# A change to a kernel

A Trainium2 kernel in raw Bass. Each change is traced through the code before it is run; then its result is given, and at the end why.

## The inputs

From the reference program:

~~~python
kernel_name = 'mk_seq_postln_d2_jaxref_r8_99eb1a'
~~~

The reference program's inputs, by name, type and shape:

~~~text
L0_attn_x: float32 [2, 1024, 128]
L0_attn_Wq: float32 [512, 128]
L0_attn_Wk: float32 [512, 128]
L0_attn_Wv: float32 [1024, 128]
L0_attn_Wg: float32 [1024, 128]
L0_attn_Wo: float32 [128, 1024]
L0_attn_gn_weight: float32 [1024]
L0_attn_gn_bias: float32 [1024]
L0_ffn_norm1_w: float32 [128]
L0_ffn_norm2_w: float32 [128]
L0_ffn_Wq: float32 [128, 128]
L0_ffn_Wdkv: float32 [64, 128]
L0_ffn_Wuk: float32 [128, 64]
L0_ffn_Wuv: float32 [128, 64]
L0_ffn_Wo: float32 [128, 128]
L0_ffn_ln_g: float32 [64]
L0_ffn_ln_b: float32 [64]
L0_ffn_gate_w: float32 [4, 128]
L0_ffn_gate_b: float32 [4]
L0_ffn_W1: float32 [4, 512, 128]
L0_ffn_b1: float32 [4, 512]
L0_ffn_W2: float32 [4, 128, 512]
L0_ffn_b2: float32 [4, 128]
L1_attn_Wq: float32 [128, 128]
L1_attn_bq: float32 [128]
L1_attn_Wk: float32 [128, 128]
L1_attn_bk: float32 [128]
L1_attn_Wv: float32 [128, 128]
L1_attn_bv: float32 [128]
L1_attn_Wo: float32 [128, 128]
L1_ffn_weight: float32 [128, 128]
~~~

## The kernel

This version passes the check below. Parts that the changes do not touch are left out, as marked.

~~~python
from contextlib import ExitStack
from itertools import accumulate
import concourse.bass as bass
from concourse import mybir
import numpy as np
F32 = mybir.dt.float32
BF16 = mybir.dt.bfloat16
I32 = mybir.dt.int32
U32 = mybir.dt.uint32
ALU = mybir.AluOpType
ACT = mybir.ActivationFunctionType
AX = mybir.AxisListType
P = 128
B, T = 2, 1024
NT = T // P
NTILE = B * NT
RH, RD, RV = 8, 64, 128
AH, AD = 16, 8
HG = 4
NG = AH // HG
NS = 3
VW = 32
KV = 64
# ... lines 24 to 26 left out
HALF = 64
Q_OF, K_OF = (0, 0, 0, 1, 1, 1, 2), (0, 1, 2, 0, 1, 2, 0)
NPROD = len(Q_OF)
SROWS = NPROD * AD
# ... lines 31 to 35 left out
QSCALE = AD ** -0.5
C = 512
QT = C // P
MAXIMA = HG * QT
O_LAG, N_LAG, Y_LAG = 2, 4, 6
SORTED = NT + NE - 1
# ... lines 42 to 83 left out
        step = HALF * k + lane[:, None] + 1
# ... lines 85 to 145 left out
        self.tensor, self.words, self.at, self.most = tensor, words, 0, 0
    def tile(self, *shape, dtype=F32, rows=P):
        n = int(np.prod(shape))
        words = n if dtype != BF16 else (n + 1) // 2
        a = self.tensor[0:rows, self.at:self.at + words]
        self.at += words
        self.most = max(self.most, self.at)
        assert self.at <= self.words, (self.at, self.words)
        if dtype != F32:
            a = a.bitcast(dtype)
        if len(shape) == 1:
            return a
        names = " ".join("abcde"[:len(shape)])
        sizes = {k: s for k, s in zip("abcde", shape)}
        return a.rearrange(f"p ({names}) -> p {names}", **sizes)
def build(nc, d, out, phases=5):
    ctx = ExitStack()
    with ctx:
        words = 52000
        A = Arena(ctx.enter_context(nc.sbuf_tensor("arena", [P, words], F32)), words)
        PS = ctx.enter_context(nc.psum_tensor("banks", [P, 8, 512], F32))
        def sem(name):
            return ctx.enter_context(nc.semaphore(name))
        def bank(b):
            return PS[:, b, :]
# ... lines 171 to 175 left out
        ys_dram = [nc.dram_tensor(f"expert_rows_{b}", [T + SORTED * P, P], F32, kind="Internal").ap() for b in range(B)]
        X = A.tile(NTILE, P)
        ident = A.tile(P)
# ... lines 179 to 181 left out
        mv = A.tile(NTILE, 2)
        newt = A.tile(2, 16)
        rstd = A.tile(16)
        epst = A.tile(2)
        sq = A.tile(P)
        xss, xrr, shift = A.tile(NTILE), A.tile(NTILE), A.tile(NTILE)
# ... lines 188 to 213 left out
        A.at = common_end
# ... lines 215 to 222 left out
        V = A.tile(B, NT, AH, VW)
# ... lines 224 to 231 left out
        kq = [[A.tile(C) for _ in range(2)] for _ in range(2)]
# ... lines 233 to 235 left out
        lat = osb[:, 0, :].rearrange("p (t e) -> p t e", e=KV)
        latT = [On[0:KV, 4 * c:4 * c + 4, :].rearrange("p t e -> p (t e)") for c in range(2)]
        lvar, lrs, ltmp = A.tile(NT), A.tile(NT), A.tile(NT)
        at = A.at
        A.at = turned_at
        hn_, hT = [A.tile(4, P) for _ in range(2)], [A.tile(C) for _ in range(2)]
# ... lines 242 to 247 stand in the diff
        norms, lnp = A.tile(2), A.tile(2, rows=KV)
        lst, lmv = A.tile(NT, 6), A.tile(NT, 2)
        latent_end = A.at
        wout = A.tile(P)
        table_at = A.at
# ... lines 253 to 258 stand in the diff
        h2T = A.tile(T)
# ... lines 260 to 265 stand in the diff
        assert A.at <= latent_end
        A.at = pick_at
        b1, gateb, steps = A.tile(NE * EM), A.tile(NE), A.tile(NT + SORTED + 1)
# ... lines 269 to 280 left out
        dve_step, pool_step, act_step = sem("dve_step"), sem("pool_step"), sem("act_step")
# ... lines 282 to 299 left out
        load2, x_ready, x_squared = sem("load_latent"), sem("x_ready"), sem("x_squared")
        counts = {}
        def chain(eng, s):
            def link(ins):
                counts[s.name] = counts.get(s.name, 0) + 1
                ins.then_inc(s, 1)
                eng.wait_ge(s, counts[s.name])
            return link
# ... lines 308 to 310 left out
        def rsqrt(eng, link, y, v, tmp):
            link(eng.tensor_scalar(y.bitcast(I32), v.bitcast(I32), -0.5, RSQRT_SEED, ALU.mult, ALU.add))
            for k in range(3):
                link(eng.scalar_tensor_tensor(out=tmp, in0=y, scalar=-0.5, in1=y, op0=ALU.mult, op1=ALU.mult))
                link(eng.tensor_tensor(tmp, tmp, v, ALU.mult))
                ins = eng.scalar_tensor_tensor(out=y, in0=tmp, scalar=1.5, in1=y, op0=ALU.add, op1=ALU.mult)
                if k < 2:
                    link(ins)
            return ins
        def root_of(eng, link, y, v, tmp):
            link(eng.tensor_tensor(y, v, epst[:, 1:2].to_broadcast(list(v.shape)), ALU.pow))
            link(eng.tensor_tensor(tmp, y, y, ALU.mult))
            link(eng.tensor_tensor(tmp, tmp, v, ALU.mult))
            link(eng.tensor_scalar(tmp, tmp, -0.5, 1.5, ALU.mult, ALU.add))
            return eng.tensor_tensor(y, y, tmp, ALU.mult)
# ... lines 326 to 336 left out
        def layer_norm(dve, link, eps, lo=0, hi=NTILE):
            v_ = nc.vector
            link(v_.tensor_scalar(rstd[:, lo:hi], mv[:, lo:hi, 1], eps, None, ALU.add))
            link(rsqrt(v_, link, newt[:, 1, lo:hi], rstd[:, lo:hi], newt[:, 0, lo:hi]))
            for i in range(lo, hi):
                ins = v_.tensor_scalar(X[:, i, :], X[:, i, :], mv[:, i, 0:1], newt[:, 1, i:i + 1],
                                       ALU.subtract, ALU.mult)
            return ins
        def squares_of_x(act, link, b):
            act.wait_ge(x_ready, b + 1)
            for i in range(b * NT, (b + 1) * NT):
                ins = nc.scalar.activation(sq, X[:, i, :], ACT.Square, accum_out=xss[:, i:i + 1])
                if i % NT < NT - 1:
                    link(ins)
                else:
                    ins.then_inc(x_squared, 1)
                    act.wait_ge(x_squared, b + 1)
# ... lines 354 to 596 left out
        def _(act):
# ... lines 598 to 604 left out
            for n in range(NTILE + 2):
# ... lines 606 to 630 left out
                if 0 <= i < NTILE:
                    act.wait_ge(g_done, i + 1)
                    ready(act, u_ready, i)
                    s_.activation(sig.rearrange("p s t -> p (s t)"), pair(0), ACT.Silu).then_inc(g_silu, 1)
                if n == NT + 3:
                    squares_of_x(act, link, 0)
            barrier(act, 1)
        load_gate, load_picks = sem("load_gate"), sem("load_picks")
# ... lines 639 to 644 stand in the diff
        KINDS = ("normed", "turned", "turned_copied", "q_made", "lat_made", "lat_normed", "lat_turned",
                 "lat_copied", "k_made", "v_made", "v_kept", "q_rot_done", "q_full", "q_part0", "q_rem",
                 "q_part1", "q_part2", "k_rot_done", "k_full", "k_part0", "k_rem", "k_part1", "k_part2")
        pj = {k: sem("p_" + k) for k in KINDS}
        part_stored = [[sem(f"{w}_parts_stored_{c}") for c in range(2)] for w in "qk"]
        PART_DMAS = (3, 3)
# ... lines 651 to 655 left out
        ring_full, ring_dve, ring_act = sem("ring_full"), sem("ring_used_by_dve"), sem("ring_used_by_act")
# ... lines 657 to 664 left out
        BLOCKS = 2 * B * NG
# ... lines 666 to 669 left out
        LOAD_AT = {7: (0, 3), 10: (1, 4), 11: (9, 12)}
        LEADS = (12, 12)
# ... lines 672 to 677 left out
        NU = len(us)
# ... lines 679 to 691 left out
        def experts_of(b):
            z = first_unit(2 * NG * (b + 1)) + 1 + Y_LAG
            one, two = 2 * b, 2 * b + 1
            pace, tile, end = ((4, 12, 17), (2, 15, 24))[b]
            at = [(-7, ("square", (b, 0))), (-6, ("square", (b, 1))), (0, ("square", (b, 2))), (1, ("square", (b, 3))),
# ... lines 697 to 699 left out
            for i in range(SORTED + 1):
                step = tile + min(i, SORTED - 1) // pace
                at += [(step, ("h", (b, i)))] * (i < SORTED) + [(step, ("y", (b, i - 1)))] * (i > 0)
                at += [(step + 1, ("put", (b, i - 1)))] * (i > 0)
# ... lines 704 to 712 stand in the diff
                scans.setdefault(scanned(u), []).append(u)
            for m in range(MS):
                end = first_unit(m + 1)
                after.setdefault(scanned(end - 1) + 1, []).extend([("M", m), ("split", m)])
                after.setdefault(end + 1 + O_LAG, []).append(("O", m))
                if m // 2 % NG == NG - 1:
# ... lines 719 to 724 stand in the diff
            for step, e in ((-10, ("L", 0)), (-10, ("L", 1)), (-9, ("W", 0)), (-8, ("T", 0)), (-7, ("T", 1)),
                            (-6, ("P", 0)), (-5, ("P", 1)), (-4, ("R", 0)), (-3, ("R", 1)),
                            (0, ("L", 2)), (2, ("Ta", 2)), (3, ("P", 2)), (4, ("R", 2))):
# ... lines 728 to 734 stand in the diff
                        seq.append(("S", (s, x)))
                    seq += pairs[x * len(pairs) // 2:(x + 1) * len(pairs) // 2]
                    if 0 < s <= NU:
# ... lines 738 to 745 stand in the diff
        by_act = list(accumulate(int(e[0] in BY_ACT or e[0] in BY_BOTH) for e in ring))
        def emptied(eng, r):
            if ring[r][0] not in BY_ACT:
                eng.wait_ge(ring_dve, by_dve[r])
            if ring[r][0] in BY_ACT or ring[r][0] in BY_BOTH:
                eng.wait_ge(ring_act, by_act[r])
# ... lines 752 to 758 stand in the diff
            return slice(i * P, (i + 1) * P)
        def attention():
            def ring_bank(r):
                return RING[r % len(RING)]
            @block.sync
            def _(sp):
                def store_parts(l, b):
                    for c in range(2):
                        cols = slice(c * C, (c + 1) * C)
# ... lines 768 to 821 left out
                def fetch_rows(b):
                    sp.wait_ge(ys_put[b], 16 * SORTED)
                    sp.wait_ge(x_summed, 2 * b)
                    rows = ys_dram[b][0:T].rearrange("(t p) o -> p t o", p=P)
# ... lines 826 to 839 left out
                store_parts(0, 0)
                for n in range(NG):
# ... lines 842 to 848 stand in the diff
                load_picks_of(0)
                for t, name in ((wqkv, "a_wqkv"), (bqk, "a_bqk")):
                    sp.dma_start(t, d[name]).then_inc(load4, 16)
                sp.dma_start(bv, d["a_bv"].to_broadcast([P, P])).then_inc(load4, 16)
# ... lines 853 to 858 stand in the diff
                load_all(8)
                load_all(9)
# ... lines 861 to 871 left out
                sp.dma_start(tw, d["t_w"]).then_inc(load5, 16)
            @block.gpsimd
# ... lines 874 to 883 stand in the diff
                        ready(pool, mrow[k % 2], PARTS * 16 * (k // 2))
                        link(g_.tensor_copy(part[0], nm1))
                        link(g_.tensor_tensor(nm2, nm1, part[0], ALU.subtract))
                        link(g_.tensor_copy(part[1], nm2))
                        g_.tensor_tensor(part[2], nm2, part[1], ALU.subtract).then_inc(m_split, 1)
# ... lines 889 to 891 left out
                        for i in range(PARTS):
                            rows = Qs[n % NS][SROWS + i:SROWS + i + HALF + 1:HALF, c].rearrange("r x (j q) -> r (x j) q", q=P)
# ... lines 894 to 899 stand in the diff
                        g_.tensor_tensor(hn[:, :, 0:P], U[:, t, :], spread(xrr[:, t], NT, P), ALU.mult) \
                          .then_inc(e_normed, 1)
                    elif kind == "sort":
                        pool.wait_ge(e_placed, k + 1)
                        pool.wait_ge(xs_cleared, 16 * B)
                        for t in range(NT):
                            g_.indirect_dma_start(xs_dram[k], bass.IndirectOffsetOnAxis(slot_i[:, t:t + 1], 0),
                                                  hn[:, t, :], None).then_inc(e_sorted[k], 16)
# ... lines 908 to 924 left out
                    elif kind == "root":
                        t = slice(k * NT, (k + 1) * NT)
                        pool.wait_ge(x_statted, 2 * (k + 1))
# ... lines 928 to 943 stand in the diff
                        parted(pool, "k_part1", k)
                        g_.tensor_tensor(parts[1][k % 2][:, 2, :], rem[1][k % 2], parts[1][k % 2][:, 1, :],
                                         ALU.subtract).then_inc(pj["k_part2"], 1)
                pool.wait_ge(load5, 16)
                g_.memset(ones, 1.0).then_inc(t_ones, 1)
# ... lines 949 to 955 stand in the diff
                for kind, k in order():
                    if kind in RINGED:
                        r = place[kind, k]
                        bk = bank(ring_bank(r))
                        if r >= len(RING):
                            emptied(pe, r - len(RING))
                    if kind == "A":
# ... lines 963 to 976 left out
                        first = ring_bank(r)
                        qc, qo = qt // QT, qt % QT * P
                        for par in range(2):
                            rows = slice(HALF * par, HALF * par + SROWS)
# ... lines 981 to 984 left out
                        for z, (one, two) in enumerate(terms):
                            for par in range(2):
# ... lines 987 to 992 stand in the diff
                        nc.tensor.transpose(bk[0:MAXIMA, 0:P], mx[k % 2][:, 0, :], ident).then_inc(ring_full, 1)
                    elif kind == "S":
# ... lines 995 to 1014 left out
                        for z in range(2 * diag):
                            for par in range(2):
                                rows = slice(HALF * par, HALF * (par + 1))
# ... lines 1018 to 1021 left out
                    elif kind == "V":
                        u, x = k
                        m, kt = us[u]
                        n, c = divmod(m, 2)
                        b, g = divmod(n % (B * NG), NG)
                        if x == 0:
# ... lines 1028 to 1033 stand in the diff
                        o = max(lo - c * C, x * C // 2)
                        end = (x + 1) * C // 2
                        for h in range(HG if o < end else 0):
# ... lines 1037 to 1123 left out
                        nc.tensor.matmul(bk, wqkv[:, "qk".index(kind), :], hT1[k % 2], start=True, stop=True) \
# ... lines 1125 to 1149 left out
            def _(act):
                link = chain(act, act_step)
                s_ = nc.scalar
                for kind, k in order():
# ... lines 1154 to 1168 left out
                    elif kind == "V":
                        u, x = k
                        m, kt = us[u]
                        if x == 1 and kt == tiles(m) - 1:
                            act.wait_ge(av_done, u + 1)
                            if m >= 2:
                                act.wait_ge(ring_full, place["O", m - 2] + 1)
                            s_.activation(osb[:, m % 2, :], bank(AV_BANK), ACT.Copy).then_inc(o_copied, 1)
                    elif kind == "square":
                        b, q = k
                        taken(act, "Y", (b, q // 2))
                        for i in range(b * NT + 2 * q, b * NT + 2 * q + 2):
                            ins = s_.activation(sq, U[:, i, :], ACT.Square, accum_out=xss[:, i:i + 1])
                            if i % 2 == 0:
# ... lines 1183 to 1188 stand in the diff
                        ready(act, m_split, k)
                        s_.activation(nm1, bank(ring_bank(r))[0:MAXIMA, 0:P], ACT.Copy, scale=-1.0).then_inc(ring_act, 1)
                    elif kind == "H":
                        r = place[kind, k]
                        act.wait_ge(ring_full, r + 1)
                        act.wait_ge(load_gate, 64)
                        s_.activation(h2T[:, k[1] * C:(k[1] + 1) * C], bank(ring_bank(r)), ACT.Copy,
                                      scale=enorm[:, 1:2]).then_inc(ring_act, 1)
                    elif kind == "x":
# ... lines 1198 to 1201 left out
                        s_.activation(hsT[:, g * C:g * C + w], bank(ring_bank(r))[:, 0:w], ACT.Copy,
                                      scale=enorm[:, 1:2]).then_inc(ring_act, 1)
                    elif kind == "h":
                        b, i = k
                        r = place[kind, k]
                        act.wait_ge(ring_full, r + 1)
                        act.wait_ge(e_biased, b + 1)
                        for z in range(EM // 2):
                            cols = slice(z * P, (z + 1) * P)
                            ins = s_.activation(hid[i % 2][:, cols], bank(ring_bank(r))[:, cols], ACT.Relu,
                                                bias=b1_of[:, i, z:z + 1])
                        ins.then_inc(ring_act, 1)
# ... lines 1214 to 1229 stand in the diff
                        r = place[kind, k]
                        act.wait_ge(ring_full, r + 1)
                        s_.activation(t_xT[:, QT * k:QT * (k + 1), :], bank(ring_bank(r)).rearrange("p (t o) -> p t o", t=QT),
                                      ACT.Copy).then_inc(ring_act, 1)
                    elif kind in ("L", "R") and k >= B:
                        act.wait_ge(x2_shift if kind == "L" else t_shift, k - B + 1)
                        for i in range(QT * k + QT // 2, QT * (k + 1)):
                            ins = s_.activation(X[:, i, :], X[:, i, :], ACT.Identity, scale=newt[:, 1, i:i + 1],
# ... lines 1238 to 1245 stand in the diff
                        s_.activation(parts[0][k % 2][:, 1, :], rem[0][k % 2], ACT.Copy).then_inc(pj["q_part1"], 1)
            @block.vector
            def _(dve):
# ... lines 1249 to 1254 left out
                for kind, k in order():
                    if kind in RINGED and kind not in BY_ACT:
                        r = place[kind, k]
                        bk = bank(ring_bank(r))
# ... lines 1259 to 1366 left out
                    elif kind == "scale":
                        dve.wait_ge(x_rooted, k // 2 + 1)
                        for i in range(k * QT, (k + 1) * QT):
                            ins = v_.tensor_scalar(X[:, i, :], X[:, i, :], mv[:, i, 0:1], newt[:, 1, i:i + 1],
                                                   ALU.subtract, ALU.mult)
# ... lines 1372 to 1381 stand in the diff
                        parted(dve, "q_part1", k)
                        v_.tensor_tensor(parts[0][k % 2][:, 2, :], rem[0][k % 2], parts[0][k % 2][:, 1, :],
                                         ALU.subtract).then_inc(pj["q_part2"], 1)
                    elif kind == "v":
                        b, c = divmod(k, 2)
                        v_.tensor_tensor(V[:, b, 4 * c:4 * c + 4, :, 0:AD],
                                         bk.rearrange("p (t h e) -> p t h e", t=4, e=AD),
                                         bv.rearrange("p (h e) -> p h e", e=AD).unsqueeze(1)
                                         .to_broadcast([P, 4, AH, AD]), ALU.add).then_inc(ring_dve, 1)
# ... lines 1391 to 1418 left out
                    elif kind == "L":
# ... lines 1420 to 1427 left out
                        for i in range(lo, lo + QT // 2 if k >= B else hi):
                            ins = v_.tensor_scalar(X[:, i, :], X[:, i, :], mv[:, i, 0:1], newt[:, 1, i:i + 1],
                                                   ALU.subtract, ALU.mult)
# ... lines 1431 to 1446 stand in the diff
        def projector(eng):
            def wait(kind, m):
                if m >= 0:
                    eng.wait_ge(pj[kind], m + 1)
# ... lines 1451 to 1463 stand in the diff
            wait(x + "_part0", m)
            wait(x + "_part1", m - 2)
            wait(x + "_part2", m - 2)
            made(e_.tensor_tensor(rem[w][m % 2], kq[w][m % 2], parts[w][m % 2][:, 0, :], ALU.subtract), x + "_rem")
        def second_part(wait, made, w, m):
            x = "qk"[w]
            wait(x + "_rem", m)
            made(nc.scalar.activation(parts[w][m % 2][:, 1, :], rem[w][m % 2], ACT.Copy), x + "_part1")
        def third_part(e_, wait, made, w, m):
            x = "qk"[w]
            wait(x + "_part1", m)
            made(e_.tensor_tensor(parts[w][m % 2][:, 2, :], rem[w][m % 2], parts[w][m % 2][:, 1, :],
                                  ALU.subtract), x + "_part2")
        def load_ones(sp):
            for k in range(NS):
                for r in range(2):
                    k_rows = Ks[k][HALF * r + SROWS:HALF * r + EROWS].rearrange("p x t -> p (x t)").bitcast(F32)
# ... lines 1481 to 1486 stand in the diff
            nc.gpsimd.memset(pads[:, :, 1:VW - AD], 0.0).then_inc(padded, 1)
        def latent_projections():
            @block.sync
            def _(sp):
                load_ones(sp)
            @block.gpsimd
# ... lines 1493 to 1499 stand in the diff
                        x = "qk"[w]
                        wait("q_rot_done" if w == 0 else "k_rot_done", m)
                        wait(x + "_rem", m - 2)
                        made(g_.tensor_tensor(kq[w][m % 2], rot1[w], rot2[w], ALU.add), kind)
                    elif kind == "k_rem":
                        first_rest(g_, wait, made, 1, m)
                    elif kind == "k_part2":
                        third_part(g_, wait, made, 1, m)
            @block.tensor
            def _(pe):
                wait, made = projector(pe)
                pe.wait_ge(load2, 160)
                for kind, m in schedule():
                    c = m % 2
                    if kind == "turned":
                        wait("normed", m)
                        wait("turned_copied", m - 1)
# ... lines 1517 to 1519 left out
                    elif kind == "q_made":
                        wait("turned_copied", m)
                        wait("q_rot_done", m - 1)
                        for z in range(2):
# ... lines 1524 to 1531 stand in the diff
                        made(ins, kind)
                    elif kind == "lat_turned":
                        wait("lat_normed", m // 2)
                        wait("lat_copied", m - 1)
# ... lines 1536 to 1538 left out
                    elif kind == "k_made":
                        wait("lat_copied", m)
# ... lines 1541 to 1551 left out
            def _(act):
                s_ = nc.scalar
                wait, made = projector(act)
                link = chain(act, act_step)
# ... lines 1556 to 1564 stand in the diff
                    elif kind == "lat_copied":
                        wait("lat_turned", m)
                        wait("v_made", m - 2)
                        made(s_.activation(latT[c], bank(7)[0:KV, :], ACT.Identity, scale=lnp[:, 0:1],
                                           bias=lnp[:, 1:2]), kind)
                    elif kind == "v_kept":
                        wait("v_made", m)
                        act.wait_ge(padded, 1)
# ... lines 1573 to 1579 stand in the diff
            def _(dve):
                v_ = nc.vector
                wait, made = projector(dve)
                link = chain(dve, dve_step)
# ... lines 1584 to 1598 stand in the diff
                            ins = v_.tensor_scalar(hn_[c][:, t, :], X[:, i, :], xrr[:, i:i + 1], None, ALU.mult)
                        made(ins, kind)
                    elif kind == "lat_normed":
                        wait("lat_made", 2 * m + 1)
# ... lines 1603 to 1667 left out
~~~

## The check

Each version is built for the chip and then run in the instruction-level simulator with its race detector on. The run must end, and the outputs must be finite and agree with the reference within bounds. A version can fail by a data race, a semaphore race, a deadlock, NaN or inf, wrong values, a read of memory that it has not written, or a refusal by the build. The simulator fills memory that was never written with NaN and refuses most reads of bytes that still belong to an earlier tile. The race detector takes semaphore waits and drains, with what follows from them, as order. Queue order serves between TensorE's matmuls and transposes, except in the row-tile case below; on another engine it does not order a compute instruction's write after an earlier compute instruction's read, whatever the distance. It also counts as data races, when nothing orders them, two engines on one PSUM bank and 32-partition quadrant, reads included; two matmuls from different row tiles of one tiling mode into one bank and quadrant; and two Pool instructions in which different Q7 cores both read or both write the same 16 partitions, the cores being counted from each operand's start partition. A wait on an engine's compute instruction covers its earlier compute instructions. Most reads of SBUF or PSUM bytes last written under another tensor's name are refused, padding included.

## Change 1, to the kernel above

~~~diff
--- before.py
+++ after.py
@@ -242,6 +242,8 @@
         rot1, rot2 = ([A.tile(C) for _ in range(2)] for _ in range(2))
         assert A.at <= turned_at + PROBS * HG * C
         A.at = max(at, retention_end)
+        lst1, lmv1 = A.tile(4, 6), [A.tile(4, 2) for _ in range(2)]
+        lvar1, lrs1, ltmp1 = ([A.tile(4) for _ in range(2)] for _ in range(3))
         latent_at = A.at
         wq2, wuk2 = A.tile(2, P), A.tile(2, P, rows=KV)
         wdkv, wuv = A.tile(KV), A.tile(P, rows=KV)
@@ -253,6 +255,7 @@
         tab_cos, tab_sin = A.tile(T), A.tile(T)
         A.at = table_at
         w1 = [A.tile(HID) for _ in range(W1S)]
+        batch1_at = A.at
         xs, hsT, hid = A.tile(SORTED, P + 1), A.tile(SORTED * P), [A.tile(HID) for _ in range(2)]
         hn = A.tile(NT, P + 1)
         yg_at = A.at
@@ -260,6 +263,12 @@
         A.at = yg_at
         yg = A.tile(NT, P)
         b2, w2, token, bqs = A.tile(NE * P), A.tile(NE * EM, P), A.tile(NT), A.tile(1)
+        A.at = batch1_at
+        hn1, hTb = [A.tile(4, P) for _ in range(2)], [A.tile(C) for _ in range(2)]
+        lat1 = [A.tile(4, KV) for _ in range(2)]
+        latT1 = [A.tile(C, rows=KV) for _ in range(2)]
+        raw = [[A.tile(C) for _ in range(2)] for _ in range(2)]
+        assert A.at <= yg_at + T
         A.at = latent_at
         wqkv, bqk, bv = A.tile(3, P), A.tile(2), A.tile(P)
         gate, enorm = A.tile(NE), A.tile(2)
@@ -639,6 +648,8 @@
         load_w1s = [sem(f"load_w1_{z}") for z in range(W1S)]
         load4, load5 = sem("load_biased"), sem("load_ternary")
         bias_scaled = sem("bias_scaled")
+        n1_scaled, n1_made = sem("batch1_scaled"), sem("batch1_normed")
+        lat_statted, lat_rooted, lat_ready = sem("lat_statted"), sem("lat_rooted"), sem("lat_ready")
         x2_shift, x2_late = sem("x2_shift"), sem("x2_late")
         t_shift, t_late = sem("t_shift"), sem("t_late")
         u_squared, x2_ready = sem("u_squared"), sem("x2_ready")
@@ -704,9 +715,20 @@
             at += [(end, ("sum", b)), (end + 1, ("stat", (b, 0))), (end + 2, ("stat", (b, 1))), (end + 2, ("root", b))]
             for c, k in enumerate((one, two)):
                 at += [(end + 4 + d + c, (kind, k)) for d, kind in (
-                    (0, "scale"), (1, "D"), (2, "q"), (2, "q_part0"), (2, "k"), (2, "k_part0"), (3, "q_rem"), (3, "k_rem"),
-                    (4, "q_part1"), (4, "k_part1"), (5, "q_part2"), (5, "k_part2"), (6, "v"))]
+                    (0, "scale"), (1, "D"), (2, "q"), (2, "k"), (6, "v"))]
+                at += [(end + 4 + d + c, (x + kind, 4 + k)) for d, kind in (
+                    (2, "_part0"), (3, "_rem"), (4, "_part1"), (5, "_part2")) for x in "qk"]
             return [(z + d, e) for d, e in at]
+        def batch1_projections():
+            first = -LEADS[0]
+            at = [(first - 3, ("hn", m)) for m in (2, 3)] + [(first - 2, ("T0", m)) for m in (2, 3)]
+            at += [(first - 1, (kind, m)) for m in (2, 3) for kind in ("Q", "lat", "q_rot", "ls")]
+            for m in (2, 3):
+                z = first + 2 + 2 * (m - 2)
+                at += [(z, ("ln", m)), (z + 1, ("KL", m)), (z + 2, ("K", m)), (z + 2, ("V0", m)), (z + 2, ("k_rot", m))]
+                at += [(z + 2 + d, ("q" + kind, m)) for d, kind in ((0, "_part0"), (1, "_rem"), (2, "_part1"), (3, "_part2"))]
+                at += [(z + 4 + d, ("k" + kind, m)) for d, kind in ((0, "_part0"), (1, "_rem"), (2, "_part1"), (3, "_part2"))]
+            return at
         def order():
             after, scans = {}, {}
             for u in range(NU):
@@ -719,6 +741,8 @@
                     bc = (m // 2 // NG, m % 2)
                     after.setdefault(end + 1 + N_LAG, []).append(("N", bc))
                     after.setdefault(end + 1 + Y_LAG, []).append(("Y", bc))
+            for step, e in batch1_projections():
+                after.setdefault(step, []).append(e)
             for b in range(B):
                 for step, e in experts_of(b):
                     after.setdefault(step, []).append(e)
@@ -728,7 +752,7 @@
                 after.setdefault(NU + step, []).append(e)
             assert max(map(len, scans.values())) <= HG // 2
             seq = []
-            for s in range(min(scans), NU + Y_LAG + 2):
+            for s in range(min(after), NU + Y_LAG + 2):
                 pairs = [("A", (u, x)) for u in scans.get(s, []) for x in range(2)]
                 for x in range(2):
                     if 0 <= s < NU:
@@ -738,8 +762,8 @@
                         seq.append(("V", (s - 1, x)))
                 seq += sorted(after.get(s, []), key=lambda e: (e[0] != "put") + (e[0] == "split"))
             return seq + [("L", 3), ("Ta", 3), ("P", 3), ("R", 3)]
-        RINGED = "A M O N Y W T Ta P H G C x h y D k q v".split()
-        BY_ACT, BY_BOTH = "M H x k q Ta".split(), "h"
+        RINGED = "A M O N Y W T Ta P H G C x h y D k q v T0 Q lat KL K V0".split()
+        BY_ACT, BY_BOTH = "M H x k q Ta T0 Q lat KL K V0".split(), "h"
         ring = [e for e in order() if e[0] in RINGED]
         place = {e: r for r, e in enumerate(ring)}
         by_dve = list(accumulate(int(e[0] not in BY_ACT) for e in ring))
@@ -752,7 +776,8 @@
         def taken(eng, kind, k):
             emptied(eng, place[kind, k])
         def parted(eng, kind, m):
-            eng.wait_ge(pj[kind], B * 2 + m + 1)
+            if m >= 0:
+                eng.wait_ge(pj[kind], m + 1)
         def scored(m):
             return HG * first_unit(m + 1)
         def rows_of(b, i):
@@ -842,7 +867,7 @@
                     load_all(n)
                 store_parts(0, 1)
                 load_all(4)
-                sp.wait_ge(pj["v_kept"], 4)
+                taken(sp, "V0", 3)
                 for t, src in ((gate, d["e_gate"]), (enorm, d["k_norm"]), (w2, d["e_w2"])):
                     sp.dma_start(t, src).then_inc(load_gate, 16)
                 sp.dma_start(b2, d["e_b2"].to_broadcast([P, NE * P])).then_inc(load_gate, 16)
@@ -853,6 +878,7 @@
                 load_all(5)
                 load_all(6)
                 load_all(7)
+                parted(sp, "k_full", 3)
                 route(0, first_unit(10) + 6)
                 fetch_rows(0)
                 store_parts(1, 0)
@@ -874,10 +900,22 @@
             def _(pool):
                 g_ = nc.gpsimd
                 link = chain(pool, pool_step)
-                pool.wait_ge(load2, 160)
-                link(g_.tensor_copy(hn[:, :, P].bitcast(U32), token.bitcast(U32)))
                 for kind, k in order():
-                    if kind == "split":
+                    if kind in ("q_rot", "k_rot"):
+                        w = "qk".index(kind[0])
+                        cols = slice((k - 2) * C, (k - 1) * C)
+                        taken(pool, "QK"[w], k)
+                        link(g_.tensor_tensor(raw[w][0], raw[w][0], tab_cos[:, cols], ALU.mult))
+                        link(g_.tensor_tensor(raw[w][1], raw[w][1], tab_sin[:, cols], ALU.mult))
+                        parted(pool, "qk"[w] + "_rem", k - 2)
+                        parted(pool, "qk"[w] + "_part0", k - 2)
+                        g_.tensor_tensor(kq[w][k % 2], raw[w][0], raw[w][1], ALU.add).then_inc(pj["qk"[w] + "_full"], 1)
+                    elif kind == "ls":
+                        c = k - 2
+                        pool.wait_ge(lat_statted, c + 1)
+                        link(g_.tensor_scalar(lvar1[c], lmv1[c][:, :, 1], 1e-5, None, ALU.add))
+                        root_of(g_, link, lrs1[c], lvar1[c], ltmp1[c]).then_inc(lat_rooted, 1)
+                    elif kind == "split":
                         n, c = divmod(k, 2)
                         part = [nmp[k % 2][:, i, :] for i in range(PARTS)]
                         taken(pool, "M", k)
@@ -894,6 +932,9 @@
                             g_.dma_start(rows, nmp[k % 2][:, i, :]).then_inc(mrow[k % 2], 16)
                     elif kind == "norm":
                         t = slice(k * NT, (k + 1) * NT)
+                        if k == 0:
+                            taken(pool, "V0", 3)
+                            link(g_.tensor_copy(hn[:, :, P].bitcast(U32), token.bitcast(U32)))
                         pool.wait_ge(u_squared, 4 * (k + 1))
                         link(g_.tensor_scalar(xss[:, t], xss[:, t], 1.0 / P, 1e-6, ALU.mult, ALU.add))
                         link(root_of(g_, link, xrr[:, t], xss[:, t], newt[:, 0, t]))
@@ -928,16 +969,18 @@
                         link(g_.tensor_scalar(rstd[:, t], mv[:, t, 1], 1e-5, None, ALU.add))
                         root_of(g_, link, newt[:, 1, t], rstd[:, t], newt[:, 0, t]).then_inc(x_rooted, 1)
                     elif kind == "k_part0":
-                        taken(pool, "k", k)
-                        stored_wait(pool, 1, 1, k)
+                        if k < 4:
+                            parted(pool, "k_full", k)
+                        else:
+                            taken(pool, "k", k - 4)
+                        stored_wait(pool, 1, k)
                         g_.tensor_copy(parts[1][k % 2][:, 0, :], kq[1][k % 2]).then_inc(pj["k_part0"], 1)
                     elif kind == "k_part1":
                         parted(pool, "k_rem", k)
                         g_.tensor_copy(parts[1][k % 2][:, 1, :], rem[1][k % 2]).then_inc(pj["k_part1"], 1)
                     elif kind == "k_rem":
                         parted(pool, "k_part0", k)
-                        if k >= 2:
-                            parted(pool, "k_part1", k - 2)
+                        parted(pool, "k_part1", k - 2)
                         g_.tensor_tensor(rem[1][k % 2], kq[1][k % 2], parts[1][k % 2][:, 0, :],
                                          ALU.subtract).then_inc(pj["k_rem"], 1)
                     elif kind == "k_part2":
@@ -949,7 +992,7 @@
             @block.tensor
             def _(pe):
                 for kind in ("q_full", "k_full", "v_kept"):
-                    pe.wait_ge(pj[kind], 4)
+                    pe.wait_ge(pj[kind], 2)
                 pe.wait_ge(load["mask"], 16)
                 steer = [None] * B
                 why = "a count of at most 3 of 3 comparisons, times 512"
@@ -987,6 +1030,36 @@
                                 rows = slice(HALF * par, HALF * (par + 1))
                                 ins = nc.tensor.matmul(bank(first + par)[:, o:o + P], masks[rows, one, :],
                                                        masks[rows, two, :], start=False, stop=z == len(terms) - 1)
+                        ins.then_inc(ring_full, 1)
+                    elif kind == "T0":
+                        pe.wait_ge(n1_made, k - 1)
+                        for t in range(4):
+                            ins = nc.tensor.transpose(bk[:, t * P:(t + 1) * P], hn1[k - 2][:, t, :], ident)
+                        ins.then_inc(ring_full, 1)
+                    elif kind in ("Q", "K"):
+                        taken(pe, "T0" if kind == "Q" else "KL", k)
+                        for z in range(2):
+                            if kind == "Q":
+                                ins = nc.tensor.matmul(bank(ring_bank(r) + z), wq2[:, z, :], hTb[k - 2], start=True, stop=True)
+                            else:
+                                ins = nc.tensor.matmul(bank(ring_bank(r) + z), wuk2[:, z, :], latT1[k - 2], start=True, stop=True)
+                        ins.then_inc(ring_full, 1)
+                    elif kind == "lat":
+                        taken(pe, "T0", k)
+                        for t in range(4):
+                            ins = nc.tensor.matmul(bk[:, t * KV:(t + 1) * KV], hTb[k - 2][:, t * P:(t + 1) * P], wdkv,
+                                                   start=True, stop=True)
+                        ins.then_inc(ring_full, 1)
+                    elif kind == "KL":
+                        pe.wait_ge(lat_ready, k - 1)
+                        for t in range(4):
+                            ins = nc.tensor.transpose(bk[0:KV, t * P:(t + 1) * P], lat1[k - 2][:, t, :], ident)
+                        ins.then_inc(ring_full, 1)
+                    elif kind == "V0":
+                        taken(pe, "KL", k)
+                        for t in range(4):
+                            ins = nc.tensor.matmul(bk[:, t * P:(t + 1) * P], latT1[k - 2][:, t * P:(t + 1) * P], wuv,
+                                                   start=True, stop=True)
                         ins.then_inc(ring_full, 1)
                     elif kind == "M":
                         pe.wait_ge(mx_ready, k + 1)
@@ -1028,6 +1101,8 @@
                             pe.wait_ge(exp_done, HG * (u + 1))
                             if kt == 0:
                                 ready(pe, o_copied, m)
+                                if m < BLOCKS and b and g == 0:
+                                    taken(pe, "V0", 3)
                                 if m >= BLOCKS and g == 0:
                                     taken(pe, "v", 2 * b + 1)
                         lo, hi = queries(m, kt)
@@ -1183,6 +1258,39 @@
                                 link(ins)
                         ins.then_inc(u_squared, 1)
                         act.wait_ge(u_squared, 4 * b + q + 1)
+                    elif kind == "hn":
+                        act.wait_ge(n1_scaled, k - 1)
+                        for t in range(4):
+                            i = 4 * k + t
+                            ins = s_.activation(hn1[k - 2][:, t, :], X[:, i, :], ACT.Copy, scale=xrr[:, i:i + 1])
+                        ins.then_inc(n1_made, 1)
+                    elif kind == "T0":
+                        act.wait_ge(ring_full, place[kind, k] + 1)
+                        s_.activation(hTb[k - 2], bank(ring_bank(place[kind, k])), ACT.Copy, scale=norms[:, 0:1]) \
+                          .then_inc(ring_act, 1)
+                    elif kind in ("Q", "K"):
+                        w = "QK".index(kind)
+                        r = place[kind, k]
+                        act.wait_ge(ring_full, r + 1)
+                        if k == 3:
+                            parted(act, "qk"[w] + "_full", k - 1)
+                        for z in range(2):
+                            ins = s_.activation(raw[w][z], bank(ring_bank(r) + z), ACT.Copy, scale=1.0 if w else QSCALE)
+                        ins.then_inc(ring_act, 1)
+                    elif kind == "lat":
+                        act.wait_ge(ring_full, place[kind, k] + 1)
+                        s_.activation(lat1[k - 2].rearrange("p t e -> p (t e)"), bank(ring_bank(place[kind, k]))[:, 0:4 * KV],
+                                      ACT.Copy).then_inc(ring_act, 1)
+                    elif kind == "KL":
+                        act.wait_ge(ring_full, place[kind, k] + 1)
+                        s_.activation(latT1[k - 2], bank(ring_bank(place[kind, k]))[0:KV, :], ACT.Identity, scale=lnp[:, 0:1],
+                                      bias=lnp[:, 1:2]).then_inc(ring_act, 1)
+                    elif kind == "V0":
+                        c = k - 2
+                        act.wait_ge(ring_full, place[kind, k] + 1)
+                        s_.activation(V[:, 1, 4 * c:4 * c + 4, :, 0:AD].rearrange("p t h e -> p (t h) e"),
+                                      bank(ring_bank(place[kind, k])).rearrange("p (x e) -> p x e", e=AD), ACT.Copy) \
+                          .then_inc(ring_act, 1)
                     elif kind == "M":
                         r = place[kind, k]
                         act.wait_ge(ring_full, r + 1)
@@ -1214,16 +1322,14 @@
                     elif kind == "k":
                         r = place[kind, k]
                         act.wait_ge(ring_full, r + 1)
-                        if k >= 2:
-                            parted(act, "k_rem", k - 2)
+                        parted(act, "k_rem", k + 2)
                         s_.activation(kq[1][k % 2], bank(ring_bank(r)), ACT.Identity, bias=bqk[:, 1:2]) \
                           .then_inc(ring_act, 1)
                     elif kind == "q":
                         r = place[kind, k]
                         act.wait_ge(ring_full, r + 1)
                         act.wait_ge(bias_scaled, 1)
-                        if k >= 2:
-                            parted(act, "q_rem", k - 2)
+                        parted(act, "q_rem", k + 2)
                         s_.activation(kq[0][k % 2], bank(ring_bank(r)), ACT.Identity, bias=bqs, scale=QSCALE) \
                           .then_inc(ring_act, 1)
                     elif kind == "Ta":
@@ -1238,8 +1344,11 @@
                                                 bias=shift[:, i:i + 1])
                         ins.then_inc(x2_late if kind == "L" else t_late, 1)
                     elif kind == "q_part0":
-                        taken(act, "q", k)
-                        stored_wait(act, 1, 0, k)
+                        if k < 4:
+                            parted(act, "q_full", k)
+                        else:
+                            taken(act, "q", k - 4)
+                        stored_wait(act, 0, k)
                         s_.activation(parts[0][k % 2][:, 0, :], kq[0][k % 2], ACT.Copy).then_inc(pj["q_part0"], 1)
                     elif kind == "q_part1":
                         parted(act, "q_rem", k)
@@ -1372,10 +1481,26 @@
                         ins.then_inc(x1_ready, 1)
                     elif kind == "D":
                         v_.tensor_copy(hT1[k % 2], bk).then_inc(ring_dve, 1)
+                    elif kind == "ls":
+                        c = k - 2
+                        taken(dve, "lat", k)
+                        for t in range(4):
+                            ins = v_.bn_stats(lst1[:, t, :], lat1[c][:, t, :])
+                        link(ins)
+                        for t in range(4):
+                            ins = v_.bn_aggr(lmv1[c][:, t, :], lst1[:, t, :])
+                        ins.then_inc(lat_statted, 1)
+                        dve.wait_ge(lat_statted, c + 1)
+                    elif kind == "ln":
+                        c = k - 2
+                        dve.wait_ge(lat_rooted, c + 1)
+                        for t in range(4):
+                            ins = v_.tensor_scalar(lat1[c][:, t, :], lat1[c][:, t, :], lmv1[c][:, t, 0:1], lrs1[c][:, t:t + 1],
+                                                   ALU.subtract, ALU.mult)
+                        ins.then_inc(lat_ready, 1)
                     elif kind == "q_rem":
                         parted(dve, "q_part0", k)
-                        if k >= 2:
-                            parted(dve, "q_part1", k - 2)
+                        parted(dve, "q_part1", k - 2)
                         v_.tensor_tensor(rem[0][k % 2], kq[0][k % 2], parts[0][k % 2][:, 0, :],
                                          ALU.subtract).then_inc(pj["q_rem"], 1)
                     elif kind == "q_part2":
@@ -1431,16 +1556,11 @@
                         ins.then_inc(x2_ready, 1)
                         dve.wait_ge(x2_ready, k + 1)
         order0 = """
-            normed:0 turned:0 normed:1 x_normed:1 turned_copied:0 x_squared:1 q_made:0 turned:1 q_rot_done:0
-            normed:2 lat_made:0 turned_copied:1 q_full:0 q_made:1 q_part0:0 lat_made:1 q_rot_done:1 normed:3
-            turned:2 lat_normed:0 q_full:1 q_part0:1 turned_copied:2 turned:3 q_made:2 turned_copied:3
-            lat_turned:0 q_rot_done:2 lat_made:2 lat_copied:0 q_rem:0 q_made:3 q_part1:0 q_rem:1 q_full:2
-            q_part2:0 q_part1:1 lat_made:3 q_part2:1 k_made:0 q_rot_done:3 lat_turned:1 k_rot_done:0 q_full:3
-            v_made:0 lat_copied:1 lat_normed:1 k_full:0 q_part0:2 k_made:1 k_part0:0 v_kept:0 k_rem:0 k_part1:0
-            k_part2:0 k_rot_done:1 lat_turned:2 v_made:1 lat_copied:2 k_full:1 lat_turned:3 k_part0:1 k_made:2
-            lat_copied:3 k_rem:1 v_kept:1 k_rot_done:2 k_part1:1 q_part0:3 k_part2:1 k_made:3 k_full:2 v_made:2
-            k_part0:2 k_rot_done:3 v_kept:2 q_rem:2 v_made:3 k_full:3 q_rem:3 v_kept:3 k_rem:2 k_part0:3
-            k_part1:2 k_rem:3 k_part2:2 k_part1:3 q_part1:2 q_part1:3 q_part2:2 k_part2:3 q_part2:3
+            normed:0 turned:0 turned_copied:0 normed:1 lat_made:0 turned:1 turned_copied:1 lat_made:1
+            q_made:0 q_made:1 lat_normed:0 q_rot_done:0 lat_turned:0 q_full:0 lat_copied:0 lat_turned:1 k_made:0
+            lat_copied:1 q_part0:0 v_made:0 k_rot_done:0 k_full:0 k_made:1 v_made:1 q_rot_done:1 k_rot_done:1 q_full:1
+            k_part0:0 k_full:1 v_kept:0 q_part0:1 k_part0:1 k_rem:0 q_rem:0 k_rem:1 q_rem:1 k_part1:0 q_part1:0
+            k_part1:1 q_part1:1 v_kept:1 q_part2:0 k_part2:0 q_part2:1 k_part2:1
         """
         def schedule():
             return [(k, int(m)) for k, m in (item.split(":") for item in order0.split())]
@@ -1451,13 +1571,13 @@
             def made(ins, kind):
                 ins.then_inc(pj[kind], 1)
             return wait, made
-        def stored_wait(eng, layer, w, m):
-            if layer * 4 + m >= 2:
-                eng.wait_ge(part_stored[w][m % 2], 16 * PART_DMAS[w] * (layer * B + m // 2))
-        def first_part(eng, wait, made, layer, w, m):
+        def stored_wait(eng, w, i):
+            if i >= 2:
+                eng.wait_ge(part_stored[w][i % 2], 16 * PART_DMAS[w] * (i // 2))
+        def first_part(eng, wait, made, w, m):
             x = "qk"[w]
             wait(x + "_full", m)
-            stored_wait(eng, layer, w, m)
+            stored_wait(eng, w, m)
             made(nc.scalar.activation(parts[w][m % 2][:, 0, :], kq[w][m % 2], ACT.Copy), x + "_part0")
         def first_rest(e_, wait, made, w, m):
             x = "qk"[w]
@@ -1481,6 +1601,20 @@
                     q_rows = Qs[k][HALF * r + MROWS:HALF * r + EROWS].rearrange("p c x t -> p (c x t)").bitcast(F32)
                     sp.dma_start(k_rows, d["c_krows"]).then_inc(ones_loaded, 16)
                     sp.dma_start(q_rows, d["c_qrows"]).then_inc(ones_loaded, 16)
+        def normalise_batch1(link):
+            g_ = nc.gpsimd
+            t = slice(NT, NTILE)
+            link(g_.tensor_scalar(rstd[:, t], mv[:, t, 1], 1e-5, None, ALU.add))
+            link(root_of(g_, link, newt[:, 1, t], rstd[:, t], newt[:, 0, t]))
+            link(g_.tensor_tensor(xss[:, t], newt[:, 1, t], newt[:, 1, t], ALU.mult))
+            link(g_.tensor_tensor(xss[:, t], xss[:, t], mv[:, t, 1], ALU.mult))
+            link(g_.tensor_scalar(xss[:, t], xss[:, t], 1e-6, None, ALU.add))
+            link(root_of(g_, link, xrr[:, t], xss[:, t], newt[:, 0, t]))
+            for c in range(2):
+                for i in range(NT + QT * c, NT + QT * (c + 1)):
+                    ins = g_.tensor_scalar(X[:, i, :], X[:, i, :], mv[:, i, 0:1], newt[:, 1, i:i + 1],
+                                           ALU.subtract, ALU.mult)
+                ins.then_inc(n1_scaled, 1)
         def pad_values(pool):
             pads = V[:, :, :, :, AD:VW].rearrange("p b t h e -> p (b t h) e")
             nc.gpsimd.memset(pads[:, :, 0:1], 1.0)
@@ -1493,7 +1627,10 @@
             def _(pool):
                 g_ = nc.gpsimd
                 wait, made = projector(pool)
+                link = chain(pool, pool_step)
+                normalise_batch1(link)
                 pad_values(pool)
+                pool.wait_ge(load2, 160)
                 for kind, m in schedule():
                     if kind in ("q_full", "k_full"):
                         w = "qk".index(kind[0])
@@ -1524,8 +1661,7 @@
                             ins = nc.tensor.matmul(bank(1 + z), wq2[:, z, :], hT[c], start=True, stop=True)
                         made(ins, kind)
                     elif kind == "lat_made":
-                        if m == 2:
-                            wait("lat_normed", 0)
+                        wait("turned_copied", m)
                         for t in range(4):
                             ins = nc.tensor.matmul(bank(3)[:, (4 * c + t) * KV:(4 * c + t + 1) * KV],
                                                    hT[c][:, t * P:(t + 1) * P], wdkv, start=True, stop=True)
@@ -1556,9 +1692,7 @@
                 act.wait_ge(load2, 160)
                 for kind, m in schedule():
                     c = m % 2
-                    if kind == "x_squared":
-                        squares_of_x(act, link, m)
-                    elif kind == "turned_copied":
+                    if kind == "turned_copied":
                         wait("turned", m)
                         wait("lat_made", m - 2)
                         made(s_.activation(hT[c], bank(0), ACT.Copy, scale=norms[:, 0:1]), kind)
@@ -1573,7 +1707,7 @@
                         made(s_.activation(V[:, m // 2, 4 * c:4 * c + 4, :, 0:AD].rearrange("p t h e -> p (t h) e"),
                                            bank(6).rearrange("p (x e) -> p x e", e=AD), ACT.Copy), kind)
                     elif kind in ("q_part0", "k_part0"):
-                        first_part(act, wait, made, 0, "qk".index(kind[0]), m)
+                        first_part(act, wait, made, "qk".index(kind[0]), m)
                     elif kind in ("q_part1", "k_part1"):
                         second_part(wait, made, "qk".index(kind[0]), m)
             @block.vector
@@ -1584,15 +1718,7 @@
                 dve.wait_ge(load2, 160)
                 for kind, m in schedule():
                     b, c = divmod(m, 2)
-                    if kind == "x_normed":
-                        layer_norm(dve, link, 1e-5, NT, NTILE).then_inc(x_ready, 1)
-                        dve.wait_ge(x_ready, B)
-                    elif kind == "normed":
-                        if m == 2:
-                            dve.wait_ge(x_squared, b + 1)
-                            t = slice(b * NT, (b + 1) * NT)
-                            link(v_.tensor_scalar(xss[:, t], xss[:, t], 1.0 / P, 1e-6, ALU.mult, ALU.add))
-                            link(rsqrt(v_, link, xrr[:, t], xss[:, t], newt[:, 0, t]))
+                    if kind == "normed":
                         wait("turned", m - 2)
                         for t in range(4):
                             i = 4 * m + t
~~~

### Trace

1. The hunks in order.
- 242: new `lst1`, `lmv1`, `lvar1`, `lrs1`, `ltmp1` before `latent_at`.
- 253/260: `batch1_at` after `w1`; `hn1`, `hTb`, `lat1`, `latT1`, `raw` overlaid on `xs`, `hsT`, `hid`, `hn`, `yg`.
- 639: five semaphores.
- 704: layer-1 part entries renumbered `4 + k`; `batch1_projections` added.
- 719/728/738: the new entries enter `order()`, its range starts at `min(after)`, six new ringed kinds all go to ScalarE.
- 752: `parted` takes absolute indices.
- 842/853: SP waits become `taken(sp, "V0", 3)` and `k_full` 3.
- 874/894/928: Pool rotates, roots, copies `token` later, handles part index up to 7.
- 949/987/1028: TensorE waits for 2, runs T0, Q, K, lat, KL, V0; V of batch 1 waits for V0.
- 1183/1214/1238: ScalarE copies and waits.
- 1372: VectorE `ls`, `ln`.
- 1431: `order0` halved.
- 1451/1481/1493 and on: `stored_wait`, `normalise_batch1`, prologue edits.

2. Space. The small tiles take 24 + 16 + 24 = 64 words. The overlay takes 1024 + 1024 + 512 + 1024 + 2048 = 5632 words, bounded by `assert A.at <= yg_at + T`; `yg` itself is NT*P = 1024 = T words, so `b2`, `w2`, `token` are clear of it. The arena total cannot be formed.

3. Does the overlay touch `tab_cos`/`tab_sin`? They hold 2048 words from `table_at`, while `batch1_at` is `table_at + W1S*HID`. HID and W1S are in left-out lines. If the product were below 2048, `hn1` would land on the tables before `q_rot` reads them. The printed lines neither show nor exclude this.

4. Prologue by engine. TensorE: turned 0, lat_made 0, turned 1, lat_made 1, q_made 0, q_made 1, lat_turned 0, 1, k_made 0, v_made 0, k_made 1, v_made 1. VectorE: normed 0, 1, lat_normed 0, q_rot 0, k_rot 0, q_rot 1, k_rot 1, then q_rem 0, 1 and q_part2 0, 1. lat_normed 0 needs lat_made 2, already issued before q_made. q_made 1 needs q_rot_done 1, which follows lat_normed 0 and q_made 0. lat_turned 1 needs lat_copied 0, which ScalarE does right after turned_copied 1. k_made 1 needs k_rot 0, which needs only k_made 0. v_made 1 needs v_kept 0; ScalarE reaches it after q_part0 0 and k_part0 0, fed by q_full 0 and k_full 0. No cycle.

5. lat_made now precedes q_made. Is `hT` ready? `wait("turned_copied", m)` was added there. Closed.

6. `normalise_batch1`: `rstd = var + eps`, `newt = rstd**-0.5`, then `xss = newt*newt*var + 1e-6`. The mean square of a centred, scaled row is var*newt², so `xrr` is right without the removed squares and without 1/P. Each dependent Pool instruction is linked. X of tiles 8..11 raises `n1_scaled` to 1, tiles 12..15 to 2; ScalarE waits `k - 1`, that is 1 and 2. The writers of `mv` and `epst` and the barrier are in left-out lines.

7. Ring start: LEADS[0] = 12, so `first` = -12. Step -15 hn 2, 3; -14 T0 2, 3; -13 Q2, lat2, q_rot2, ls2, Q3, lat3, q_rot3, ls3. ScalarE Q3 waits q_full 3, made by Pool's q_rot2, which waits for Q2's copy and the prologue's q_rem and q_part0. Pool ls2 stands before q_rot3 and needs lat2's copy, which ScalarE makes before Q3. No cycle. Q and K fill `ring_bank(r) + z`, as A fills `first + par`; RING is unseen, but A needs the same pair.

8. Prologue banks at the handover: is a wait of 2 enough? q_full 2 follows the reads of banks 1 and 2, k_full 2 those of K's banks, v_kept 2 that of bank 6; banks 0, 3 and 7 were read before the data that feeds those. `rot1`, `rot2`, `hT` and `hn_` are finished by the same chain, so probabilities may overwrite them.

9. Middle steps: ln2 at -10, KL2 -9, K2, V0 2, k_rot2 and q_part0 2 at -8, then ln3; KL3 -7; K3, V0 3 and k_rot3 at -6. `lst1` is shared: bn_stats of c = 1 follows `dve.wait_ge(lat_statted, 1)`, which covers the bn_aggr reads. `link(ins)` covers bn_stats' reads of `lat1` before ln rewrites it. lat_rooted 1, 2 match c + 1 and lat_ready 1, 2 match k - 1. K3's copy into `raw[1]` waits k_full 3, after k_rot2's final read. The column slices are 0:512 and 512:1024.

10. `kq[1][0]` is overwritten by k_rot2: it waits k_rem 1 and k_part0 1, both readers. For k_rot3 the counts are 2 and 2. `rem[1][0]` at k_rem 2 also had the reader k_part2 0 on Pool, and queue order does not help; but Pool's k_part0 2 waited `stored_wait` 48, and the store of part 0 follows k_part2 0. The exact waits in `store_parts` are left out.

11. Semaphore race on k_part0: ScalarE increments twice, then Pool. Pool's k_rem 1 waited for 2 before its own first increment. For k_part1, Pool's k_part2 1 waited for 2. Closed.

12. Layer 1: index 4 gives `stored_wait` 16*3*2 = 96, the old value. ScalarE k with k = 0 waits k_rem 3, the read of m = 2 from `kq[1][0]`; k = 2 waits 5, the old value. `taken(pool, "k", k - 4)` names the existing places 0..3.

13. Reuse of the overlay. Could the hn column copy overwrite `raw` under k_rot3? Its last instruction is not linked, but Pool's k_part0 3 waits k_full 4 before norm 0, and that covers q_rot3 too. V0 3 covers the ScalarE and TensorE users. `sp` waits k_full 4 before `route`, so table reads and `raw` are finished.

14. `wqkv` and its neighbours overwrite `wq2`, `wuk2` and the start of `wdkv`. V0 3 follows K3 in the ring, and its ring_act count covers all earlier copies. SP reaches it after load_all(4) and store_parts(0, 1); the inputs of store_parts(0, 1) end near step -1, and neither needs anything from it. Closed.

15. V of batch 1: V0 writes `V[:, 1, ...]` for c = 0, 1; TensorE waits V0 3 at kt = 0, g = 0, b = 1, m < 16. Pads were waited on by ScalarE in v_kept. The operands are legal: Pool reads only SBUF (the Trainium skill's PSUM page bars GpSimd from PSUM), and every PSUM read is ScalarE's.

16. Weighing. No printed line gives a fault. The riskiest new access is Pool's read of `raw` and the tables in k_rot3 against the later `hn` copy and SP loads, closed by `parted(pool, "k_full", k)` and `parted(sp, "k_full", 3)`. What remains open is W1S*HID against 2048 and the total space. The forecast is a pass.

Verdict before the run: it passes the check (chance of passing: 73 in 100).

### Result

The version passed the check. It also gave the right result on a Trainium2 chip.

## Why change 1 passed

A near version failed with a data race:

~~~text
RaceCondition: Single-core race (core 0)
WRITE(arena) without proper synchronization with prior op READ(arena) which is PE instruction #1079, but this WRITE is only synchronized with PE instructions through #1078.
Prior Instruction I-2816 :  PE Matmult out=[dt.float32@banks_set+1536:[[4096, 128], [1, 64]]] in=[dt.float32@arena_set+39949:[[52000, 128], [1, 64]], dt.float32@arena_set+15077:[[52000, 128], [1, 128]]] start_tensor_calc=True stop_tensor_calc=True tile_size=(128, 128) tile_position=(0, 0) 
[cut]
~~~

From that version to this one:

~~~diff
--- before.py
+++ after.py
@@ -1662,4 +1662,5 @@
                         made(ins, kind)
                     elif kind == "lat_made":
+                        wait("turned_copied", m)
                         for t in range(4):
                             ins = nc.tensor.matmul(bank(3)[:, (4 * c + t) * KV:(4 * c + t + 1) * KV],
~~~

The place where this could most easily break is the shortened `order0`. In the old order every `q_made:m` stood before `lat_made:m`. The `wait("turned_copied", m)` in `q_made` therefore also held TensorE before the later `hT[c]` reads of `lat_made`. The new order issues `lat_made:0` and `lat_made:1` before `q_made:0`, so that inherited wait comes too late. The passing version puts `wait("turned_copied", m)` into `lat_made` itself.

The near version lacks only that line. Its message names a Matmult into `banks_set+1536`, which is 3 x 512, the start of bank 3. It is 64 columns wide, which fits c = 0, t = 0. The operand at `arena_set+15077` is then likely `hT[0][:, 0:P]`, and the one at `arena_set+39949` likely `wdkv`. The unnamed write is likely ScalarE's `turned_copied:0` into `hT[0]`. It waits for `turned`, so it is ordered only through #1078, likely the last transpose, and not after #1079.

The message reports a write after a read, so the matmul came first and read `hT[0]` before its data was there. The rule, from the task's description of the check, is that semaphore waits make order between engines. The skill's architecture page agrees that engines synchronise only through semaphores.

The trace in hindsight. The forecast was right. Step 5 decided it: it saw that `lat_made` now precedes `q_made`, asked whether `hT` is ready, and closed this with the added wait, which is exactly what the near version lacks. Step 16 ranked `raw` and the tables in `k_rot` as riskiest. No run shown tests that choice. 

The pass settles, for the check, the doubts on `W1S*HID` against 2048 words (step 3) and on total space (step 2). The argument of step 10 for `rem[1][0]` leans on waits in `store_parts` that are left out, but the printed wait of k_rem 2 for k_part0 3, which is Pool's own increment, covers Pool's earlier k_part2 0 too. Steps 4, 7, 8 and 14 also lean on left-out lines: the waits of `k_made` and `v_made`, the contents of `RING`, the readers of banks 1 and 2, and `load_all`.

To carry over. When a schedule is reordered, list for each step moved earlier on an engine the waits it inherited from steps that used to precede it there, and check that each one it needs is now made by the step itself or by a step still ahead of it on that engine.
